# A change to a kernel

A Trainium2 kernel in raw Bass. Each change is traced through the code before it is run; then its result is given, and at the end why.

## The inputs

The reference program's inputs, by name, type and shape:

~~~text
x: float32 [16, 1024, 512]
ctx_768: float32 [16, 64, 384]
L0_xattn_Wq: float32 [512, 512]
L0_xattn_Wk: float32 [384, 512]
L0_xattn_Wv: float32 [384, 512]
L0_xattn_Wo: float32 [512, 512]
L0_xattn_bo: float32 [512]
L0_ffn_gate_w: bfloat16 [32, 512]
L0_ffn_bias: float32 [32]
L0_ffn_W1: bfloat16 [32, 512, 256]
L0_ffn_W3: bfloat16 [32, 512, 256]
L0_ffn_W2: bfloat16 [32, 256, 512]
L0_ffn_sw1: bfloat16 [256, 512]
L0_ffn_sw3: bfloat16 [256, 512]
L0_ffn_sw2: bfloat16 [512, 256]
~~~

## The kernel

This version passes the check below. Parts that the changes do not touch are left out, as marked.

~~~python
from contextlib import ExitStack
import concourse.bass as bass
from concourse import mybir
F32 = mybir.dt.float32
F32R = mybir.dt.float32r
F16 = mybir.dt.float16
BF16 = mybir.dt.bfloat16
I32 = mybir.dt.int32
U32 = mybir.dt.uint32
ALU = mybir.AluOpType
ACT = mybir.ActivationFunctionType
AX = mybir.AxisListType
P = 128
B, S, D = 16, 1024, 512
SKV, DC = 64, 384
H, DH = 8, 64
KD, KC = D // P, DC // P
PAIRS = H // 2
E, TOP, CAP, I = 32, 4, 512, 256
TOKENS = B * S
TILES = TOKENS // P
# ... lines 22 to 27 left out
EPS = 1e-5
SKIP = float(1 << 20)
MAGIC = 1597463007.0
# ... lines 31 to 50 left out
    def count(self):
        v = self.value()
        return max(v, 0) if isinstance(v, int) else v
class Step:
    def __init__(self, it, s):
        self.it, self.s = it, s
    def at(self, lag, per=1, total=TILES):
        n = Index(self.it, BODY, self.s - lag)
        if n.c % per:
            return None
        n = n // per
        if isinstance(self.it, int) and not 0 <= n.value() < total:
            return None
        return n
    def group(self, lag):
        return self.at(lag, 4, GROUPS)
    def batch(self, lag):
        return self.at(lag, TPB, B)
# ... lines 69 to 76 left out
def build(nc, x, xT, ctxT, wqT, wk, wv, wo, bo, gateT, bias, w1, w3, w2, sw1T, sw3T, sw2T, out):
    x2aug = nc.dram_tensor("x2aug", (TOKENS + PAD, ROW), F32, kind="Internal").ap()
    table = nc.dram_tensor("slot_table", (SLOTS, 1), I32, kind="Internal").ap()
    set_up_and_tokens(nc, x, xT, ctxT, wqT, wk, wv, wo, bo, gateT, bias, sw1T, sw3T, sw2T, out, x2aug, table)
    experts(nc, w1, w3, w2, out, x2aug, table)
def set_up_and_tokens(nc, x, xT, ctxT, wqT, wk, wv, wo, bo, gateT, bias, sw1T, sw3T, sw2T, out, x2aug, table):
    stack = ExitStack()
    with stack:
# ... lines 85 to 92 left out
        wk_sb = sb("wk_sb", [P, KC, H * DH], F32)
        wv_sb = sb("wv_sb", [P, KC, H * DH], F32)
# ... lines 95 to 97 left out
        gate_sb = sb("gate_sb", [P, KD, E], BF16)
        bias_sb = sb("bias_sb", [P, E], F32)
        up_sb = sb("up_sb", [P, KD, 2 * I], BF16)
        down_sb = sb("down_sb", [P, KI, D], F32R)
        ident = sb("ident", [P, P], F32)
        earlier = sb("earlier", [P, P], BF16)
        ones = sb("ones", [P, P], BF16)
        iota_e = sb("iota_e", [P, E], F32)
        tok = sb("tok", [P, 16], I32)
        xr = sb("xr", [P, 16, D], F32)
        xt = sb("xt", [P, 2, KD, P], F32)
        xt_h = sb("xt_h", [P, 2, KD, P], F32R)
        xt_l = sb("xt_l", [P, 2, KD, P], F32R)
        a_h = sb("a_h", [P, 2, KD, D], F32R)
        a_l = sb("a_l", [P, 2, KD, D], F32R)
# ... lines 113 to 118 left out
        below = sb("below", [P, H, SKV], F32)
        prob = sb("prob", [P, 2, H, SKV], F32)
        pt_h = sb("pt_h", [P, PAIRS, P], F32R)
        pt_l = sb("pt_l", [P, PAIRS, P], F32R)
        top_s = sb("top_s", [P, H], F32)
        sums = sb("sums", [P, H], F32)
        rsum = sb("rsum", [P, H], F32)
        x2 = sb("x2", [P, 2, D], F32)
        x2t_h = sb("x2t_h", [P, 2, KD, 4 * P], F16)
        x2t_l = sb("x2t_l", [P, 2, KD, 4 * P], F16)
# ... lines 129 to 137 left out
        mv2 = sb("mv2", [P, 2], F32)
        nt2 = sb("nt2", [P, 3], F32)
        rs2 = sb("rs2", [P, 1], F32)
        nb2 = sb("nb2", [P, 1], F32)
# ... lines 142 to 149 left out
        before = sb("before", [P, E], BF16)
# ... lines 151 to 158 left out
        slot = sb("slot", [P, 2, 4 * TOP], I32)
        S_ps, TP_ps, O_ps, TX_ps = pb("S_ps"), pb("TP_ps"), pb("O_ps"), pb("TX_ps")
        G_ps, U_ps, PREP_ps, R_ps = pb("G_ps"), pb("U_ps"), pb("PREP_ps"), pb("R_ps")
        logit_ps = R_ps[:, 0:4 * E].rearrange("p (i e) -> p i e", i=4)
# ... lines 163 to 166 left out
        with rawstack:
            zrow = xr[:, 8:10, :].rearrange("p a d -> p (a d)")[:, 0:ROW]
            fill = xr[:, 10, 0:SLOTS // P].bitcast(I32)
            down_raw = xr[:, 11, :].bitcast(BF16).rearrange("p (c d) -> p c d", c=KI)
            bo_raw = xr[0:1, 12, :]
            mean_q = xr[:, 13, 0:PAIRS]
            with nc.Block() as block:
                @block.sync
                def _(sp):
# ... lines 176 to 183 left out
                    sp.dma_start(gate_sb[:, :, :], gateT.rearrange("(c p) e -> p c e", p=P)).then_inc(raw_load, 16)
                    sp.dma_start(bias_sb[:, :], bias).then_inc(raw_load, 16)
# ... lines 186 to 194 left out
                def _(pool):
                    pool.memset(zrow, 0.0).then_inc(set_p, 1)
                    pool.iota(fill.rearrange("p (e c) -> p e c", e=E), [[0, E], [1, CAP // P]], base=TOKENS,
                              channel_multiplier=CAP // P).then_inc(set_p, 1)
                    pool.iota(tok[:, :], [[P, 16]], base=0, channel_multiplier=1).then_inc(set_p, 1)
                    pool.iota(iota_e[:, :], [[1, E]], base=0, channel_multiplier=0, allow_small_or_imprecise_dtypes=True).then_inc(set_p, 1)
# ... lines 201 to 207 left out
                    pool.affine_select(out=ident[:, :], in_=ident[:, :], compare_op=ALU.not_equal, fill=1.0,
                                       base=0, pattern=[[-1, P]], channel_multiplier=1).then_inc(set_p, 1)
                    pool.affine_select(out=earlier[:, :], in_=earlier[:, :], compare_op=ALU.is_ge, fill=1.0,
                                       base=0, pattern=[[-1, P]], channel_multiplier=1).then_inc(set_p, 1)
                @block.vector
                def _(dve):
# ... lines 214 to 217 left out
                    dve.tensor_reduce(mean_q, wqc[:, :, :], AX.X, ALU.add).then_inc(set_v, 1)
                    dve.wait_ge(set_v, 3)
                    dve.tensor_scalar(mean_q, mean_q, 1.0 / D, None, ALU.mult).then_inc(set_v, 1)
# ... lines 221 to 231 left out
        xt_loaded = [sem(f"xt_loaded{t}") for t in range(2)]
        ctx_loaded = sem("ctx_loaded")
        out_stored = [sem(f"out_stored{g}") for g in range(4)]
        x2_stored = [sem(f"x2_stored{t}") for t in range(2)]
        w_stored = [sem(f"w_stored{g}") for g in range(2)]
        scattered = [sem(f"scattered{g}") for g in range(4)]
        xt_hi, xt_lo = sem("xt_hi"), sem("xt_lo")
        scores_done, probs_t_done, o_done = sem("scores_done"), sem("probs_t_done"), sem("o_done")
        x2_t_done, logits_done = sem("x2_t_done"), sem("logits_done")
        max_done, below_done, sum_done, rsum_done = sem("max_done"), sem("below_done"), sem("sum_done"), sem("rsum_done")
        exp_done, pt_hi, x2_done, x2t_hi = sem("exp_done"), sem("pt_hi"), sem("x2_done"), sem("x2t_hi")
        prob_done = sem("prob_done")
        pt_lo, x1_done, x2t_lo = sem("pt_lo"), sem("x1_done"), sem("x2t_lo")
        bn1, agg1, ln1 = sem("bn1"), sem("agg1"), sem("ln1")
        bn2, agg2, ln2 = sem("bn2"), sem("agg2"), sem("ln2")
        prep_done, prep_hi, prep_lo = sem("prep_done"), sem("prep_hi"), sem("prep_lo")
        g_done, u_done = sem("g_done"), sem("u_done")
        g_free, u_free = sem("g_free"), sem("u_free")
        th_done, ht_hi, ht_lo = sem("th_done"), sem("ht_hi"), sem("ht_lo")
        lexp_done, rank_done = sem("lexp_done"), sem("rank_done")
        route_a, route_b = sem("route_a"), sem("route_b")
        joined = sem("joined")
# ... lines 254 to 260 stand in the diff
        x2_tiles = x2aug[0:TOKENS, :].rearrange("(t p) r -> t p r", p=P)
        w_groups = x2aug[0:TOKENS, :].rearrange("(g i p) r -> g p i r", i=4, p=P)
        ctx_batches = ctxT.rearrange("b (c p) j -> b p c j", p=P)
        with nc.Block() as block:
            @block.sync
            def _(sp):
                def step(k):
                    b = k.batch(0)
                    if b is not None:
                        sp.wait_ge(prep_done, (b * 9 - 8).count())
                        sp.dma_start(ctx_sb[:, :, :], ctx_batches[b.value()]).then_inc(ctx_loaded, 16)
                    g = k.group(18)
                    if g is not None:
                        sp.wait_ge(g_free, (g * 4 + 4).count())
                        sp.wait_ge(u_free, (g * 4 + 4).count())
                        r = g % 4
                        sp.dma_start(out_groups[g.value()], xr[:, 4 * r:4 * r + 4, :]).then_inc(out_stored[r], 16)
                    g = k.group(3)
                    if g is not None:
                        r = g % 4
                        sp.wait_ge(out_stored[r], ((g // 4) * 16).count())
                        sp.dma_start(xr[:, 4 * r:4 * r + 4, :], x_groups[g.value()]).then_inc(x_loaded[r], 16)
                    t = k.at(5)
# ... lines 284 to 287 left out
                    g = k.group(17)
# ... lines 289 to 291 left out
                    t = k.at(10)
                    if t is not None:
                        sp.wait_ge(x2_done, (t + 1).count())
                        sp.dma_start(x2_tiles[t.value()][:, 0:D], x2[:, t % 2, :]).then_inc(x2_stored[t % 2], 16)
# ... lines 296 to 298 left out
                for r in range(2):
                    sp.wait_ge(x2_stored[r], TILES // 2 * 16)
                    sp.wait_ge(w_stored[r], GROUPS // 2 * 16)
            @block.tensor
            def _(pe):
                def prep_chunk(b, j):
                    pe.wait_ge(prep_hi, (b * 9 + j + 1).count())
                    if j < KD:
                        for p in range(PAIRS):
                            last = pe.matmul(PREP_ps[:, p * P:(p + 1) * P], wqc[:, p, j * P:(j + 1) * P],
                                             kbd[:, p, :], start=True, stop=True)
                    else:
                        p = j - KD
                        last = pe.matmul(PREP_ps[:, :], vbd[:, p, :], wo_sb[:, p, :], start=True, stop=(p > 0))
                        if p == 0:
                            pe.matmul(PREP_ps[:, :], head0[:, :], bo_hi[:, :], start=False, stop=False)
                            last = pe.matmul(PREP_ps[:, :], head0[:, :], bo_lo[:, :], start=False, stop=True)
                    last.then_inc(prep_done, 1)
                def up_half(bank, w0, g, c):
                    n = 0
                    for kc in range(KD):
                        for part in (x2t_h, x2t_l):
                            last = pe.matmul(bank[:, :], up_sb[:, kc, w0 + c * P:w0 + (c + 1) * P],
                                             part[:, g % 2, kc, :], start=(n == 0), stop=(n == 2 * KD - 1))
                            n += 1
                    return last
                def down_tile(bank, i):
                    n = 0
                    for c in range(KI):
                        for part in (ht_h, ht_l):
                            last = pe.matmul(bank[:, :], part[:, c, i * P:(i + 1) * P], down_sb[:, c, :],
                                             start=(n == 0), stop=(n == 2 * KI - 1))
                            n += 1
                    return last
                def step(k):
                    t = k.at(8)
                    if t is not None:
# ... lines 336 to 343 left out
                        for kc in range(KD):
                            for left, right in ((xt_h, a_h), (xt_h, a_l), (xt_l, a_h)):
                                last = pe.matmul(S_ps[:, :], left[:, t % 2, kc, :], right[:, b % 2, kc, :],
                                                 start=(n == 0), stop=(n == 3 * KD - 1))
                                n += 1
                        last.then_inc(scores_done, 1)
# ... lines 350 to 353 left out
                            prep_chunk(b, s8 - 1)
                    else:
                        b = k.batch(TPB)
                        if b is not None:
                            prep_chunk(b, TPB - 1)
                    g = k.group(16)
                    if g is not None:
                        pe.wait_ge(route_a, (g * ROUTE_A + ROUTE_A).count())
                        pe.wait_ge(route_b, (g * ROUTE_B).count())
                        pe.matmul(rank_ps, earlier[:, :], member[:, :, :], start=True, stop=False)
                        for i in range(3):
                            pe.matmul(rank_ps[:, i + 1:4, :], ones[:, :],
                                      member[:, i:i + 1, :].to_broadcast([P, 3 - i, E]), start=False, stop=False)
                        pe.matmul(rank_ps, ones[:, :], before[:, :].unsqueeze(1).to_broadcast([P, 4, E]),
                                  start=False, stop=True).then_inc(rank_done, 1)
                    t = k.at(9)
                    if t is not None:
                        pe.wait_ge(prob_done, (t + 1).count())
                        pe.wait_ge(pt_hi, t.count())
                        pe.wait_ge(pt_lo, t.count())
                        for p in range(PAIRS):
                            last = pe.transpose(TP_ps[:, p * P:(p + 1) * P],
# ... lines 376 to 395 stand in the diff
                            pe.wait_ge(x2t_hi, (g * 4 + 4).count())
                            pe.wait_ge(x2t_lo, (g * 4 + 4).count())
                            pe.wait_ge(g_free, (g * 4 + c).count())
                            up_half(G_ps, 0, g, c).then_inc(g_done, 1)
                            pe.wait_ge(u_free, (g * 4 + c).count())
                            up_half(U_ps, I, g, c).then_inc(u_done, 1)
                    for j in range(2):
                        g = k.group(16 + j)
                        if g is not None:
                            pe.wait_ge(ht_hi, (g * 2 + 2).count())
                            pe.wait_ge(ht_lo, (g * 2 + 2).count())
                            pe.wait_ge(g_free, (g * 4 + 2 + j).count())
                            down_tile(G_ps, 2 * j).then_inc(g_done, 1)
                            pe.wait_ge(u_free, (g * 4 + 2 + j).count())
                            down_tile(U_ps, 2 * j + 1).then_inc(u_done, 1)
                    t = k.at(9)
                    if t is not None:
                        b = t // TPB
                        if t % TPB == 0:
                            pe.wait_ge(prep_hi, (b * 9 + 9).count())
                            pe.wait_ge(prep_lo, (b * 8 + 8).count())
                        pe.wait_ge(pt_hi, (t + 1).count())
                        pe.wait_ge(pt_lo, (t + 1).count())
                        pe.wait_ge(x1_done, t.count())
                        n = 0
                        for p in range(PAIRS):
                            for left, right in ((pt_h, m_h), (pt_h, m_l), (pt_l, m_h)):
                                last = pe.matmul(O_ps[:, :], left[:, p, :], right[:, b % 2, p, :],
# ... lines 424 to 429 stand in the diff
                        pe.wait_ge(x2t_hi, t.count())
                        pe.wait_ge(x2t_lo, t.count())
                        for kc in range(KD):
                            last = pe.transpose(TX_ps[:, kc * P:(kc + 1) * P], x2[:, t % 2, kc * P:(kc + 1) * P],
                                                ident[:, :])
                        last.then_inc(x2_t_done, 1)
                    b = k.batch(0)
                    if b is not None:
                        pe.wait_ge(ctx_loaded, (b * 16 + 16).count())
                        pe.wait_ge(prep_hi, (b * 9).count())
                        for n, w in enumerate((wk_sb, wv_sb)):
                            for p in range(PAIRS):
                                col = n * PAIRS * SKV + p * SKV
                                for kc in range(KC):
                                    last = pe.matmul(PREP_ps[:, col:col + SKV], w[:, kc, p * P:(p + 1) * P],
                                                     ctx_sb[:, kc, :], start=(kc == 0), stop=(kc == KC - 1))
                        last.then_inc(prep_done, 1)
                steps(pe, step)
            @block.scalar
            def _(act):
                def step(k):
                    b = k.batch(1)
                    if b is not None:
                        act.wait_ge(prep_done, (b * 9 + 1).count())
                        kv = PREP_ps[:, :].rearrange("p (n q j) -> p n q j", n=2, q=PAIRS)
                        for n, (dst, scale) in enumerate(((kbd, DH ** -0.5), (vbd, 1.0))):
                            for h in range(2):
                                r = slice(h * DH, (h + 1) * DH)
                                last = act.activation(dst[r, :, h * SKV:(h + 1) * SKV], kv[r, n], ACT.Copy, scale=scale)
                        last.then_inc(prep_hi, 1)
                    g = k.group(15)
                    if g is not None:
# ... lines 462 to 474 stand in the diff
                        act.wait_ge(o_done, t.count())
                        act.activation(pt_h[:, :, :].rearrange("p a b -> p (a b)"), TP_ps[:, :], ACT.Copy).then_inc(pt_hi, 1)
                    t = k.at(8)
                    if t is not None:
                        g, i = t // 4, t % 4
                        act.wait_ge(below_done, (t + 1).count())
                        act.wait_ge(ln1, ((g + 1) * LN1_OPS).count())
                        act.wait_ge(probs_t_done, (t - 1).count())
                        act.activation(prob[:, t % 2, :, :], below[:, :, :], ACT.Exp,
                                       scale=rs1[:, g % 2, i:i + 1]).then_inc(exp_done, 1)
                    s8 = k.s % TPB
                    b, j = (k.batch(s8), s8 - 1) if s8 else (k.batch(TPB), TPB - 1)
                    if b is not None:
                        act.wait_ge(prep_done, (b * 9 + j + 2).count())
                        act.wait_ge(prep_lo, (b * 8 + j).count())
                        act.activation(prep_full[:, :], PREP_ps[:, :], ACT.Copy)
                        if j < KD:
                            act.wait_ge(scores_done, (b * TPB - TPB).count())
                            dst = a_h[:, b % 2, j, :]
                        else:
                            act.wait_ge(o_done, (b * TPB - TPB).count())
                            dst = m_h[:, b % 2, j - KD, :]
                        act.activation(dst, PREP_ps[:, :], ACT.Copy).then_inc(prep_hi, 1)
                    for c in range(2):
                        g = k.group(14 + c)
                        if g is not None:
                            act.wait_ge(g_done, (g * 4 + c + 1).count())
                            act.wait_ge(u_free, (g * 4 + c).count())
                            act.activation(th[:, :], G_ps[:, :], ACT.Tanh, scale=0.5).then_inc(th_done, 1)
                    t = k.at(7)
                    if t is not None:
# ... lines 506 to 511 stand in the diff
                            act.wait_ge(u_free, (g * 4 + c + 1).count())
                            act.wait_ge(u_done, (g * 4).count())
                            act.activation(ht_h[:, c, :], hid[:, :], ACT.Copy).then_inc(ht_hi, 1)
                    t = k.at(10)
                    if t is not None:
                        g, i = t // 4, t % 4
                        act.wait_ge(x2_t_done, (t + 1).count())
                        act.wait_ge(u_done, (g * 4 - 6).count())
                        act.activation(x2t_h[:, g % 2, :, i * P:(i + 1) * P],
                                       TX_ps[:, :].rearrange("p (c t) -> p c t", c=KD), ACT.Copy).then_inc(x2t_hi, 1)
                steps(act, step)
            @block.gpsimd
            def _(pool):
                def step(k):
                    s8 = (k.s - 1) % TPB
                    b, j = (k.batch(s8 + 1), s8 - 1) if s8 else (k.batch(TPB + 1), TPB - 1)
                    if b is not None:
                        pool.wait_ge(prep_hi, (b * 9 + j + 2).count())
                        hi, lo = (a_h, a_l) if j < KD else (m_h, m_l)
                        pool.tensor_tensor(lo[:, b % 2, j % KD, :], prep_full[:, :], hi[:, b % 2, j % KD, :].bitcast(F32),
                                           ALU.subtract).then_inc(prep_lo, 1)
                    t = k.at(7)
# ... lines 534 to 537 left out
                    t = k.at(8)
                    if t is not None:
                        pool.wait_ge(rsum_done, (t + 1).count())
                        pool.tensor_tensor(prob[:, t % 2, :, :], prob[:, t % 2, :, :],
                                           rsum[:, :].unsqueeze(2).to_broadcast([P, H, SKV]), ALU.mult).then_inc(prob_done, 1)
                    for c in range(2):
                        g = k.group(14 + c)
# ... lines 545 to 548 left out
                    for i in range(4):
                        g = k.group(18 + i)
                        if g is None:
                            continue
                        r = g % 4
                        again = not (isinstance(g.value(), int) and g.value() < 4)
                        if i == 0:
                            pool.wait_ge(slots_ready, (g + 1).count())
                            pool.sem_inc(passed, 1)
                            if again:
                                pool.wait_ge(scattered[r], ((g // 4) * 256).count())
                                pool.sem_inc(passed, 1)
                                pool.tensor_scalar(tok[:, 4 * r:4 * r + 4], tok[:, 4 * r:4 * r + 4], float(BODY * P), None,
                                                   ALU.add).then_inc(tok_ready, 1)
                                pool.wait_ge(tok_ready, (g - 3).count())
                                pool.sem_inc(passed, 1)
                        for q in range(TOP):
                            pool.indirect_dma_start(
                                table, bass.IndirectOffsetOnAxis(ap=slot[:, g % 2, i * TOP + q:i * TOP + q + 1], axis=0),
                                tok[:, 4 * r + i:4 * r + i + 1], None, bounds_check=SLOTS - 1,
                                oob_is_err=False).then_inc(scattered[r], 16)
                steps(pool, step)
                for r in range(4):
# ... lines 572 to 596 stand in the diff
                        dve.wait_ge(o_done, (t + 1).count())
                        x1 = xr[:, t % 16, :]
# ... lines 599 to 634 stand in the diff
                            continue
                        if half == 0:
                            dve.wait_ge(x_loaded[g % 4], ((g // 4) * 16 + 16).count())
# ... lines 638 to 643 stand in the diff
                            dve.bn_aggr(mv1[:, i, :], st1[:, i, :]).then_inc(agg1, 1)
                        if half == 1:
# ... lines 646 to 651 stand in the diff
                            dve.wait_ge(th_done, (g * 2 + c + 1).count())
                            dve.scalar_tensor_tensor(th[:, :], th[:, :], 1.0, G_ps[:, :], ALU.add, ALU.mult).then_inc(g_free, 1)
                        g = k.group(16 + c)
                        if g is not None:
# ... lines 656 to 661 stand in the diff
                        def link(ins):
                            n[0] += 1
                            ins.then_inc(route_a, 1)
                        def sync():
                            dve.wait_ge(route_a, (g * ROUTE_A + n[0]).count())
                        dve.wait_ge(lexp_done, (g + 1).count())
                        link(dve.tensor_scalar(lexp[:, :, :], lexp[:, :, :], 1.0, None, ALU.add))
                        sync()
                        link(dve.reciprocal(score[:, :, :], lexp[:, :, :]))
                        sync()
                        link(dve.tensor_tensor(biased[:, :, :], score[:, :, :],
                                               bias_sb[:, :].unsqueeze(1).to_broadcast([P, 4, E]), ALU.add))
                        dve.wait_ge(route_a, (g * ROUTE_A + n[0]).count())
                        dve.sem_inc(passed, 1)
                        for i in range(4):
                            link(dve.max(best[:, i, :], biased[:, i, :]))
                        dve.wait_ge(route_a, (g * ROUTE_A + n[0]).count())
                        dve.sem_inc(passed, 1)
                        for i in range(4):
                            link(dve.max_index(best_at[:, i, :], best[:, i, :], biased[:, i, :]))
                        sync()
                        link(dve.tensor_copy(best_f[:, :, :], best_at[:, :, 0:TOP]))
                        sync()
                        dve.wait_ge(route_b, (g * ROUTE_B).count())
                        link(dve.tensor_tensor(
# ... lines 687 to 691 left out
                        if not (isinstance(g.value(), int) and g.value() == 0):
                            dve.tensor_reduce(gsum[:, :], member[:, :, :].rearrange("p i e -> p e i"), AX.X, ALU.add).then_inc(joined, 1)
                            dve.wait_ge(joined, (g * 2 - 1).count())
                            dve.tensor_tensor(before[:, :], before[:, :], gsum[:, :], ALU.add).then_inc(joined, 1)
                            dve.wait_ge(joined, (g * 2).count())
                        with nc.allow_low_precision("counts of zero and one are exact"):
                            link(dve.tensor_reduce(member[:, :, :], pick[:, :, :].rearrange("p (i k) e -> p i e k", k=TOP),
                                                   AX.X, ALU.add))
                        assert n[0] == ROUTE_A, n
                    g = k.group(16)
                    if g is not None:
                        n = [0]
                        def link(ins):
                            n[0] += 1
                            ins.then_inc(route_b, 1)
                            dve.wait_ge(route_b, (g * ROUTE_B + n[0]).count())
                        dve.wait_ge(route_a, (g * ROUTE_A + ROUTE_A).count())
                        link(dve.tensor_tensor(wm[:, :, :], member[:, :, :], score[:, :, :], ALU.mult))
                        link(dve.tensor_reduce(wsum[:, :], wm[:, :, :], AX.X, ALU.add))
                        link(dve.tensor_scalar(wsum[:, :], wsum[:, :], 1e-12, None, ALU.max))
                        link(dve.reciprocal(wr[:, :], wsum[:, :]))
                        link(dve.tensor_scalar(wr[:, :], wr[:, :], 0.5, None, ALU.mult))
                        dve.wait_ge(w_stored[g % 2], ((g // 2) * 16).count())
                        dve.tensor_tensor(wfull[:, g % 2], wm[:, :, :], wr[:, :].unsqueeze(2).to_broadcast([P, 4, E]),
                                          ALU.mult).then_inc(w_ready, 1)
                    g = k.group(17)
                    if g is not None:
                        n = [5]
                        def link(ins):
                            n[0] += 1
                            ins.then_inc(route_b, 1)
                            dve.wait_ge(route_b, (g * ROUTE_B + n[0]).count())
                        dve.wait_ge(rank_done, (g + 1).count())
                        link(dve.tensor_tensor(pick[:, :, :].rearrange("p (i k) e -> p i k e", k=TOP),
                                               pick[:, :, :].rearrange("p (i k) e -> p i k e", k=TOP),
                                               rank_ps.unsqueeze(2).to_broadcast([P, 4, TOP, E]), ALU.mult))
                        link(dve.tensor_reduce(pos_k[:, :], pick[:, :, :], AX.X, ALU.add))
                        link(dve.tensor_scalar(over[:, :], pos_k[:, :], float(CAP), SKIP, ALU.is_ge, ALU.mult))
                        link(dve.scalar_tensor_tensor(slot_f[:, :], best_f[:, :, :].rearrange("p i k -> p (i k)"), float(CAP),
                                                      pos_k[:, :], ALU.mult, ALU.add))
                        dve.wait_ge(scattered[(g - 2) % 4], (((g - 2) // 4) * 256 + 256).count())
                        dve.tensor_tensor(slot[:, g % 2, :], slot_f[:, :], over[:, :], ALU.add).then_inc(slots_ready, 1)
                        assert n[0] == ROUTE_B, n
                    for c in range(2):
                        g = k.group(14 + c)
                        if g is not None:
# ... lines 738 to 740 left out
                            dve.tensor_tensor(hid[:, :], th[:, :], U_ps[:, :], ALU.mult).then_inc(u_free, 1)
                        g = k.group(16 + c)
                        if g is not None:
                            o = xr[:, 4 * (g % 4) + 2 * c + 1, :]
                            dve.wait_ge(u_done, (g * 4 + 3 + c).count())
                            dve.scalar_tensor_tensor(o, U_ps[:, :], 0.5, o, ALU.mult, ALU.add).then_inc(u_free, 1)
                    t = k.at(10)
                    if t is not None:
                        g, i = t // 4, t % 4
                        dve.wait_ge(x2t_hi, (t + 1).count())
                        dst = (slice(None), g % 2, slice(None), slice(i * P, (i + 1) * P))
                        dve.tensor_tensor(x2t_l[dst], TX_ps[:, :].rearrange("p (c t) -> p c t", c=KD), x2t_h[dst],
                                          ALU.subtract).then_inc(x2t_lo, 1)
# ... lines 754 to 757 left out
class ExpertStep:
    def __init__(self, it, s):
        self.it, self.s = it, s
    def at(self, lag):
        n = Index(self.it, EBODY, self.s - lag)
        if isinstance(self.it, int) and not 0 <= n.value() < E:
            return None
        return n
# ... lines 766 to 773 left out
def experts(nc, w1, w3, w2, out, x2aug, table):
    stack = ExitStack()
    with stack:
# ... lines 777 to 784 left out
        idx_g = sb("idx_g", [P, 4, CHUNKS], I32)
        idx_s = sb("idx_s", [P, 4, CHUNKS], I32)
        rows = sb("rows", [P, 4, CHUNKS, ROW], F32R)
        up_w = sb("up_w", [P, 4, KD, 2 * I], BF16)
        down_raw = sb("down_raw", [P, 4, KI, D], BF16)
        down_w = sb("down_w", [P, 2, KI, D], F32R)
        xe_h = sb("xe_h", [P, 2, KD, CAP], F16)
        xe_l = sb("xe_l", [P, 2, KD, CAP], F16)
        the = sb("the", [P, 2, CAP], F32)
# ... lines 794 to 817 left out
        with nc.Block() as block:
            @block.sync
            def _(sp):
                def step(k):
                    e = k.at(0)
# ... lines 823 to 835 left out
            def _(pool):
                pool.memset(ident_f[:, :], 0.0).then_inc(ident_p, 1)
                pool.wait_ge(ident_p, 1)
                pool.affine_select(out=ident_f[:, :], in_=ident_f[:, :], compare_op=ALU.not_equal, fill=1.0,
                                   base=0, pattern=[[-1, P]], channel_multiplier=1).then_inc(ident_p, 1)
                def step(k):
                    e = k.at(0)
# ... lines 843 to 852 left out
                    e = k.at(4)
                    if e is not None:
# ... lines 855 to 859 left out
                        for c in range(CHUNKS):
                            pool.indirect_dma_start(
                                out, bass.IndirectOffsetOnAxis(ap=idx_s[:, r, c:c + 1], axis=0),
                                ye[:, e % 2, c, :], None, bounds_check=TOKENS + PAD - 1, oob_is_err=True,
                                compute_op=ALU.add).then_inc(added, 16)
# ... lines 865 to 867 left out
            def _(pe):
                def up_half(bank, e, w0, c):
                    n = 0
                    for kc in range(KD):
                        for part in (xe_h, xe_l):
                            last = pe.matmul(bank[:, :], up_w[:, e % 4, kc, w0 + c * P:w0 + (c + 1) * P],
                                             part[:, e % 2, kc, :], start=(n == 0), stop=(n == 2 * KD - 1))
                            n += 1
                    return last
                def down_chunk(e, i):
                    pe.wait_ge(y_read, (e * CHUNKS + i - 1).count())
                    n = 0
                    for c in range(KI):
                        for part in (he_h, he_l):
                            last = pe.matmul(YE_ps[i % 2][:, :], part[:, e % 2, c, i * P:(i + 1) * P],
                                             down_w[:, e % 2, c, :], start=(n == 0), stop=(n == 2 * KI - 1))
                            n += 1
                    last.then_inc(y_done, 1)
                def step(k):
                    for c in range(KI):
                        e = k.at(2)
# ... lines 889 to 897 left out
                        e = k.at(3)
# ... lines 899 to 905 left out
                    e = k.at(1)
                    if e is not None:
                        pe.wait_ge(gathered[e % 4], ((e // 4) * 64 + 64).count())
                        for i in range(CHUNKS):
                            pe.wait_ge(t_hi, (e * CHUNKS + i - 1).count())
                            pe.wait_ge(t_lo, (e * CHUNKS + i - 1).count())
                            for kc in range(KD):
                                last = pe.transpose(TE_ps[i % 2][:, kc * P:(kc + 1) * P].bitcast(F32R),
                                                    rows[:, e % 4, i, kc * P:(kc + 1) * P], ident_r[:, :])
                            last.then_inc(t_done, 1)
# ... lines 916 to 918 left out
            def _(act):
                act.wait_ge(ident_p, 2)
                act.activation(ident_r[:, :], ident_f[:, :], ACT.Copy).then_inc(ident_ready, 1)
                def step(k):
                    e = k.at(2)
                    if e is not None:
                        for c in range(KI):
                            act.wait_ge(ge_done, (e * 2 + c + 1).count())
                            act.wait_ge(gte_done, (e * 2 + c - 1).count())
                            act.activation(the[:, c, :], GE_ps[c][:, :], ACT.Tanh, scale=0.5).then_inc(the_done, 1)
# ... lines 929 to 935 left out
                    e = k.at(1)
                    if e is not None:
                        for i in range(CHUNKS):
                            act.wait_ge(t_done, (e * CHUNKS + i + 1).count())
                            act.wait_ge(ue_done, (e * 2 - 2).count())
                            act.activation(xe_h[:, e % 2, :, i * P:(i + 1) * P],
                                           TE_ps[i % 2][:, :].rearrange("p (c t) -> p c t", c=KD), ACT.Copy).then_inc(t_hi, 1)
                expert_steps(act, step)
            @block.vector
            def _(dve):
                def weighted(k, i):
                    e = k.at(3)
# ... lines 948 to 953 left out
                    dve.tensor_scalar(ye[:, e % 2, i, :], YE_ps[i % 2][:, :], w, None, ALU.mult).then_inc(y_read, 1)
                def step(k):
                    e = k.at(2)
                    for c in range(KI):
                        if e is not None:
                            dve.wait_ge(the_done, (e * 2 + c + 1).count())
                            dve.wait_ge(hie_done, (e * 2 + c - 1).count())
                            dve.scalar_tensor_tensor(gte[:, c, :], the[:, c, :], 1.0, GE_ps[c][:, :], ALU.add, ALU.mult).then_inc(gte_done, 1)
# ... lines 962 to 964 left out
                            dve.tensor_tensor(hie[:, c, :], gte[:, c, :], UE_ps[c][:, :], ALU.mult).then_inc(hie_done, 1)
# ... lines 966 to 971 left out
                    e = k.at(1)
                    if e is not None:
                        for i in range(CHUNKS):
                            dve.wait_ge(t_hi, (e * CHUNKS + i + 1).count())
                            dst = (slice(None), e % 2, slice(None), slice(i * P, (i + 1) * P))
                            dve.tensor_tensor(xe_l[dst], TE_ps[i % 2][:, :].rearrange("p (c t) -> p c t", c=KD), xe_h[dst],
                                              ALU.subtract).then_inc(t_lo, 1)
                expert_steps(dve, step)
def kernel(**inputs):
# ... lines 981 to 986 left out
    arrays = {
        "x": x,
        "xT": x.reshape(TILES, P, KD, P).transpose(0, 3, 2, 1),
# ... lines 990 to 996 left out
        "bias": np.broadcast_to(plain("L0_ffn_bias"), (P, E)),
# ... lines 998 to 1011 left out
~~~

## The check

Each version is built for the chip and then run in the instruction-level simulator with its race detector on. The run must end, and the outputs must be finite and agree with the reference within bounds. A version can fail by a data race, a semaphore race, a deadlock, NaN or inf, wrong values, a read of memory that it has not written, or a refusal by the build. The simulator fills memory that was never written with NaN and refuses most reads of bytes that still belong to an earlier tile.

## Change 1, to the kernel above

~~~diff
--- before.py
+++ after.py
@@ -254,7 +254,7 @@
         w_ready, slots_ready = sem("w_ready"), sem("slots_ready")
         passed = sem("passed")
         tok_ready = sem("tok_ready")
-        LN1_OPS, LN2_OPS = 12, 11
+        LN1_OPS, LN2_OPS = 12, 13
         ROUTE_A, ROUTE_B = 14, 9
         x_groups = x[0:TOKENS, :].rearrange("(g i p) d -> g p i d", i=4, p=P)
         out_groups = out[0:TOKENS, :].rearrange("(g i p) d -> g p i d", i=4, p=P)
@@ -376,20 +376,6 @@
                                                 prob[:, t % 2, 2 * p:2 * p + 2, :].rearrange("p h j -> p (h j)"),
                                                 ident[:, :])
                         last.then_inc(probs_t_done, 1)
-                    t = k.at(11)
-                    if t is not None:
-                        g, i = t // 4, t % 4
-                        pe.wait_ge(x2t_hi, (t + 1).count())
-                        pe.wait_ge(x2t_lo, (t + 1).count())
-                        if i == 0:
-                            pe.wait_ge(lexp_done, g.count())
-                        n = 0
-                        for kc in range(KD):
-                            for part in (x2t_h, x2t_l):
-                                last = pe.matmul(logit_ps[:, i, :], part[:, g % 2, kc, i * P:(i + 1) * P],
-                                                 gate_sb[:, kc, :], start=(n == 0), stop=(n == 2 * KD - 1))
-                                n += 1
-                        last.then_inc(logits_done, 1)
                     for c in range(2):
                         g = k.group(14 + c)
                         if g is not None:
@@ -424,6 +410,20 @@
                                                  start=(n == 0), stop=(n == 3 * PAIRS - 1))
                                 n += 1
                         last.then_inc(o_done, 1)
+                    t = k.at(11)
+                    if t is not None:
+                        g, i = t // 4, t % 4
+                        pe.wait_ge(x2t_hi, (t + 1).count())
+                        pe.wait_ge(x2t_lo, (t + 1).count())
+                        if i == 0:
+                            pe.wait_ge(lexp_done, g.count())
+                        n = 0
+                        for kc in range(KD):
+                            for part in (x2t_h, x2t_l):
+                                last = pe.matmul(logit_ps[:, i, :], part[:, g % 2, kc, i * P:(i + 1) * P],
+                                                 gate_sb[:, kc, :], start=(n == 0), stop=(n == 2 * KD - 1))
+                                n += 1
+                        last.then_inc(logits_done, 1)
                     t = k.at(10)
                     if t is not None:
                         pe.wait_ge(x2_done, (t + 1).count())
@@ -462,13 +462,6 @@
                         act.wait_ge(logits_done, (g * 4 + 4).count())
                         act.wait_ge(route_a, (g * ROUTE_A).count())
                         act.activation(lexp[:, :, :], logit_ps, ACT.Exp, scale=-1.0).then_inc(lexp_done, 1)
-                    t = k.at(10)
-                    if t is not None:
-                        act.wait_ge(ln2, ((t + 1) * LN2_OPS).count())
-                        act.wait_ge(x2_t_done, (t - 1).count())
-                        act.wait_ge(x2_stored[t % 2], ((t // 2) * 16).count())
-                        act.activation(x2[:, t % 2, :], xr[:, t % 16, :], ACT.Identity, bias=nb2[:, 0:1],
-                                       scale=rs2[:, 0:1]).then_inc(x2_done, 1)
                     t = k.at(9)
                     if t is not None:
                         act.wait_ge(probs_t_done, (t + 1).count())
@@ -506,6 +499,13 @@
                         act.wait_ge(xt_loaded[t % 2], ((t // 2) * 16 + 16).count())
                         act.wait_ge(scores_done, (t - 1).count())
                         act.activation(xt_h[:, t % 2, :, :], xt[:, t % 2, :, :], ACT.Copy).then_inc(xt_hi, 1)
+                    t = k.at(10)
+                    if t is not None:
+                        act.wait_ge(ln2, ((t + 1) * LN2_OPS).count())
+                        act.wait_ge(x2_t_done, (t - 1).count())
+                        act.wait_ge(x2_stored[t % 2], ((t // 2) * 16).count())
+                        act.activation(x2[:, t % 2, :], xr[:, t % 16, :], ACT.Identity, bias=nb2[:, 0:1],
+                                       scale=rs2[:, 0:1]).then_inc(x2_done, 1)
                     for c in range(2):
                         g = k.group(14 + c)
                         if g is not None:
@@ -572,25 +572,40 @@
                     pool.wait_ge(scattered[r], GROUPS // 4 * 256)
             @block.vector
             def _(dve):
-                def inv_std(sem_, base, var, v, a, y, vh=None):
+                def inv_std(sem_, base, var, v, a, y):
                     n = [0]
                     def link(ins):
                         n[0] += 1
                         ins.then_inc(sem_, 1)
                         dve.wait_ge(sem_, (base + n[0]).count())
-                    if vh is not None:
-                        link(dve.tensor_scalar(vh, var, EPS, -0.5, ALU.add, ALU.mult))
                     link(dve.tensor_scalar(v, var, EPS, None, ALU.add))
                     link(dve.tensor_scalar(a.bitcast(I32), v.bitcast(I32), 1, None, ALU.logical_shift_right))
                     link(dve.tensor_scalar(y.bitcast(I32), a.bitcast(I32), -1.0, MAGIC, ALU.mult, ALU.add))
                     for _ in range(3):
-                        if vh is not None:
-                            link(dve.tensor_scalar(a, y, y, vh, ALU.mult, ALU.mult))
-                            link(dve.tensor_scalar(y, a, 1.5, y, ALU.add, ALU.mult))
+                        link(dve.tensor_tensor(a, y, y, ALU.mult))
+                        link(dve.scalar_tensor_tensor(a, a, -0.5, v, ALU.mult, ALU.mult))
+                        link(dve.scalar_tensor_tensor(y, a, 1.5, y, ALU.add, ALU.mult))
+                def ln2_ops(t, first, end):
+                    if t is None:
+                        return
+                    v, a, y = nt2[:, 0:1], nt2[:, 1:2], rs2[:, 0:1]
+                    for n in range(first, end):
+                        dve.wait_ge(agg2, (t + 1).count()) if n == 0 else dve.wait_ge(ln2, (t * LN2_OPS + n).count())
+                        if n == 0:
+                            ins = dve.tensor_scalar(v, mv2[:, 1:2], EPS, None, ALU.add)
+                        elif n == 1:
+                            ins = dve.tensor_scalar(a.bitcast(I32), v.bitcast(I32), 1, None, ALU.logical_shift_right)
+                        elif n == 2:
+                            ins = dve.tensor_scalar(y.bitcast(I32), a.bitcast(I32), -1.0, MAGIC, ALU.mult, ALU.add)
+                        elif n == LN2_OPS - 1:
+                            ins = dve.scalar_tensor_tensor(nb2[:, :], mv2[:, 0:1], -1.0, y, ALU.mult, ALU.mult)
+                        elif n % 3 == 0:
+                            ins = dve.tensor_tensor(a, y, y, ALU.mult)
+                        elif n % 3 == 1:
+                            ins = dve.scalar_tensor_tensor(a, a, -0.5, v, ALU.mult, ALU.mult)
                         else:
-                            link(dve.tensor_tensor(a, y, y, ALU.mult))
-                            link(dve.scalar_tensor_tensor(a, a, -0.5, v, ALU.mult, ALU.mult))
-                            link(dve.scalar_tensor_tensor(y, a, 1.5, y, ALU.add, ALU.mult))
+                            ins = dve.scalar_tensor_tensor(y, a, 1.5, y, ALU.add, ALU.mult)
+                        ins.then_inc(ln2, 1)
                 def step(k):
                     t = k.at(10)
                     if t is not None:
@@ -599,36 +614,42 @@
                         dve.tensor_tensor(x1, x1, O_ps[:, :], ALU.add).then_inc(x1_done, 1)
                         dve.wait_ge(x1_done, (t + 1).count())
                         dve.bn_stats(st2[:, :], x1).then_inc(bn2, 1)
+                    t8 = k.at(8)
+                    if t8 is not None:
+                        heads = S_ps[:, :].rearrange("p (h j) -> p h j", h=H)
+                        dve.wait_ge(scores_done, (t8 + 1).count())
+                        dve.tensor_reduce(top_s[:, :], heads, AX.X, ALU.max).then_inc(max_done, 1)
+                    if t is not None:
                         dve.wait_ge(bn2, (t + 1).count())
                         dve.wait_ge(x2_done, t.count())
                         dve.sem_inc(passed, 1)
                         dve.bn_aggr(mv2[:, :], st2[:, :]).then_inc(agg2, 1)
-                        dve.wait_ge(agg2, (t + 1).count())
-                        inv_std(ln2, t * LN2_OPS, mv2[:, 1:2], nt2[:, 0:1], nt2[:, 1:2], rs2[:, 0:1], nt2[:, 2:3])
-                        dve.scalar_tensor_tensor(nb2[:, :], mv2[:, 0:1], -1.0, rs2[:, :], ALU.mult, ALU.mult).then_inc(ln2, 1)
-                    t8 = k.at(8)
                     if t8 is not None:
                         t = t8
-                        heads = S_ps[:, :].rearrange("p (h j) -> p h j", h=H)
-                        dve.wait_ge(scores_done, (t + 1).count())
-                        dve.tensor_reduce(top_s[:, :], heads, AX.X, ALU.max).then_inc(max_done, 1)
                         dve.wait_ge(max_done, (t + 1).count())
                         dve.wait_ge(exp_done, t.count())
                         dve.tensor_tensor(below[:, :, :], heads, top_s[:, :].unsqueeze(2).to_broadcast([P, H, SKV]),
                                           ALU.subtract).then_inc(below_done, 1)
+                    t10 = k.at(10)
+                    ln2_ops(t10, 0, 1)
                     t = k.at(9)
                     if t is not None:
                         dve.wait_ge(pt_hi, (t + 1).count())
                         dve.tensor_tensor(pt_l[:, :, :].rearrange("p a b -> p (a b)"), TP_ps[:, :],
                                           pt_h[:, :, :].rearrange("p a b -> p (a b)").bitcast(F32),
                                           ALU.subtract).then_inc(pt_lo, 1)
+                    ln2_ops(t10, 1, 2)
                     if t8 is not None:
                         t = t8
                         dve.wait_ge(exp_done, (t + 1).count())
                         dve.tensor_reduce(sums[:, :], prob[:, t % 2, :, :], AX.X, ALU.add).then_inc(sum_done, 1)
+                        ln2_ops(t10, 2, 3)
                         dve.wait_ge(sum_done, (t + 1).count())
                         dve.wait_ge(prob_done, t.count())
                         dve.reciprocal(rsum[:, :], sums[:, :]).then_inc(rsum_done, 1)
+                    else:
+                        ln2_ops(t10, 2, 3)
+                    ln2_ops(t10, 3, 4)
                     for half in range(2):
                         g = k.group(5 + half)
                         if g is None:
@@ -638,6 +659,7 @@
                         for i in (2 * half, 2 * half + 1):
                             dve.wait_ge(agg1, (g * 4 + i - 3).count())
                             dve.bn_stats(st1[:, i, :], xr[:, 4 * (g % 4) + i, :]).then_inc(bn1, 1)
+                            ln2_ops(t10, 4 + i % 2, 5 + i % 2)
                         for i in (2 * half, 2 * half + 1):
                             dve.wait_ge(bn1, (g * 4 + i + 1).count())
                             dve.sem_inc(passed, 1)
@@ -646,6 +668,9 @@
                             dve.wait_ge(agg1, (g * 4 + 4).count())
                             dve.wait_ge(exp_done, (g * 4 - 4).count())
                             inv_std(ln1, g * LN1_OPS, mv1[:, :, 1], nt1[:, 0, :], nt1[:, 1, :], rs1[:, g % 2, :])
+                    if k.s % 4 not in (1, 2) or k.group(5) is None and k.group(6) is None:
+                        ln2_ops(t10, 4, 6)
+                    ln2_ops(t10, 6, 7)
                     for c in range(2):
                         g = k.group(14 + c)
                         if g is not None:
@@ -656,6 +681,7 @@
                             o = xr[:, 4 * (g % 4) + 2 * c, :]
                             dve.wait_ge(g_done, (g * 4 + 3 + c).count())
                             dve.scalar_tensor_tensor(o, G_ps[:, :], 0.5, o, ALU.mult, ALU.add).then_inc(g_free, 1)
+                    ln2_ops(t10, 7, LN2_OPS)
                     g = k.group(15)
                     if g is not None:
                         n = [0]
~~~

### Trace

1. Hunks in order.
- `LN2_OPS` goes from 11 to 13; it scales the `ln2` waits.
- PE: the logits block, `k.at(11)`, moves from before the up and down matmuls to after the `O_ps` matmuls. It touches `logit_ps` (in `R_ps`), `x2t_h/l`, `lexp_done` and `logits_done`.
- ACT: the x2 block, `k.at(10)`, moves from before `pt_h` to after `xt_h`. It touches `x2`, `xr`, `nb2`, `rs2`, `ln2` and `x2_done`.
- DVE: `inv_std` loses `vh`. A new `ln2_ops(t, first, end)` issues the second norm's chain in pieces, on `nt2`, `rs2`, `nb2`, `mv2` and `ln2`.
- DVE step: max moves before `bn_aggr`, and the `ln2_ops` pieces sit among `below`, `pt_l`, `sums`, `rsum`, `bn_stats` and the G combine.

2. Count of `ln2` increments. Ops 0, 1 and 2 are the start value; ops 3 to 11 are three rounds of n%3 = 0, 1, 2; op 12 is `nb2`. That makes 13.
Pieces: 0, 1, 2, 3, then 4 and 5, then 6, then 7 to 12. Op 2 runs in exactly one branch of `if t8 is not None`.
For ops 4 and 5, `k.group(5)` is live at s%4 = 1 with i = 0, 1, giving 4 and 5. `k.group(6)` is live at s%4 = 2 with i = 2, 3, giving 4 and 5 again.
Other residues, or both groups out of range at the tail, take `ln2_ops(t10, 4, 6)`. No trip issues them twice or drops them. ACT's `(t + 1) * LN2_OPS` is met exactly by `nb2`.

3. Arithmetic. Round: a = y·y; a = (a·-0.5)·v; y = (a+1.5)·y. This is the Newton step without `vh`. For `inv_std` the default branch was already this form, so `ln1` keeps 3 + 9 = 12 = `LN1_OPS`. Operands are [P,1] SBUF columns of types used before. Values hold.

4. Do the chain buffers have hazards? VectorE needs a wait for a same-engine read after write; the Trainium skill says its DRAIN does not make this safe. Op n waits `ln2 >= t*13+n`, which is op n-1's increment, and op 0 waits `agg2`.
Reuse: `bn_aggr` waits `x2_done >= t`, so ACT has read `nb2` and `rs2` of t-1, and ACT had itself waited for all 13 ops of t-1. So `mv2`, `nt2`, `rs2` and `nb2` are free. `st2` of t-1 was read before `agg2` of t-1, which DVE waited for. Each semaphore here has one incrementing engine, with increments in order. These close.

5. Deadlock from the moved x2 in ACT? In step s DVE waits, before finishing `ln2`, on `pt_hi(s-9)`, `exp_done(s-8)`, and at group 14+c on `th_done`. ACT issues pt_h, exp and tanh all before x2 now.
Tanh waits `g_done` from PE's up half in step s, which needs x2t up to t = 4g+3, made by step 4g+13, before 4g+14. The down tiles need `ht_hi` from step 4g+15. PE's `O_ps` matmuls wait `pt_hi` and `pt_lo`, both ahead of the G combine in DVE.
`xt_h` waits `scores_done >= t-1`, step s-1's scores. x2 thus waits only on work that needs nothing of this x2, and no cycle appears.

6. Deadlock from the moved logits? At t = 4g (step 4g+11) they wait `lexp_done >= g`. That lexp is early in the same ACT step and needs logits of t = 4g-1, from step 4g+10. Nobody waits in step s for the step's logits: lexp comes at 4g+15, after t = 4g+3 at 4g+14. Closed.

7. Is the old `x2t` slot still read by late logits? ACT overwrites a slot after `u_done >= 4g-6`, the second up half of group g-2, in step 4g+7. The last logits of that group are in step 4g+6, earlier on PE, which completes matmuls in order. Closed.

8. Who else uses the logits' bank? `logit_ps = R_ps[:, 0:4 * E]` takes 128 of 512 columns. The eight `pb` tensors account for the eight banks. The definition of `rank_ps` is left out; the printed allocation shows seven banks with other whole-bank or 512-column uses and `R_ps` sliced to a quarter, so `rank_ps` belongs in the rest of `R_ps`.
The Trainium skill says a TensorE write and a VectorE read of one bank and quadrant collide, disjoint columns included. So logits writes must be ordered against DVE's read of `rank_ps` at group 17.

9. The order before the change, for rank group g. PE writes rank in step 4g+16; DVE reads it in step 4g+17, after `rank_done`. The logits near it:
- Step 4g+16 and step 4g+17 (t = 4g+6): these preceded PE's `down_tile(G_ps, 2 * j).then_inc(g_done, 1)` with j = 1 in step 4g+17. DVE's loop waits there, `dve.wait_ge(g_done, (g * 4 + 3 + c).count())` with c = 1, ahead of the rank read. So they were finished.
- Step 4g+18 (t = 4g+7): waits `x2t_lo >= 4g+8`, which DVE increments at the end of step 4g+17, after the rank read had been waited for through `route_b`.

10. The same after the change, with g = 0. In step 17 PE now runs: down tiles j = 1 with `g_done` to 4, then `O_ps` for t = 8, then logits for t = 6 into columns 64 to 95 of `R_ps`.
DVE in step 17 waits `g_done >= 4`, combines, runs `ln2_ops(t10, 7, LN2_OPS)`, waits `rank_done >= 1` (step 16), and issues the multiply that reads `rank_ps`. Is the logits write before that read? `g_done` 4 is now raised before the logits, `rank_done` is from step 16, and `u_done` is waited only later in DVE's step. The waits on `scores_done`, `pt_hi` and `exp_done` reach nothing past the logits.

11. Is the read before the write? The logits wait `x2t_hi` and `x2t_lo >= 7`, from t = 6, raised in step 16, and i = 2 so no lexp wait. The preceding `O_ps` matmuls wait `pt_lo >= 9`, which DVE raises early in step 17, and `x1_done >= 8`. Neither reaches the rank read, which comes later in step 17. So neither direction is ordered.
Step 16's logits remain safe, since they precede step 17's down tile on PE. The pair recurs for every g whose step 4g+17 carries live logits.

12. Are the two near in time? After `pt_lo`, PE does the twelve `O_ps` matmuls and then eight small logits matmuls. DVE after `pt_lo` does the sums, bn_stats, the chain with its waits, and the G combine, then the rank read. Both streams take several operations from the same release point, so an overlap is plausible, and no wait excludes it.

13. The other accesses to that bank: lexp's read in step 4g+15 precedes that step's logits through `lexp_done`, and precedes rank through `route_a`. Those stay closed.

14. Weighing: the chain split, counts and engine orders hold. The moved logits lose the `g_done` edge that kept them off the bank while DVE reads the ranks. The forecast is a PSUM bank conflict between PE's logits write and DVE's rank read, first in step 17. The reservation is the unseen `rank_ps` line and whether the detector flags disjoint columns that no wait orders.

Verdict before the run: it fails with a data race (chance of passing: 14 in 100).

### Result

The version failed with a data race.

~~~text
PsumBankConflict: PSUM bank conflict (core 0): DVE READ(R_ps) and the earlier PE WRITE(R_ps) both use PSUM bank 7, partitions 0-31, and nothing orders them: the earlier instruction is PE instruction #521 and engine DVE is only synchronized with PE instructions through #497.
Prior Instruction I-1437 :  PE Matmult out=[dt.float32@R_ps_set+64:[[512, 128], [1, 32]]] in=[dt.bfloat16@gate_sb_set+96:[[128, 128], [1, 32]], dt.float16@x2t_l_set+3840:[[4096, 128], [1, 128]]] start_tensor_calc=False stop_tensor_calc=True tile_size=(128, 128) tile_position=(0, 0)  update:S[logits_done]++1
Current Instruction I-7842 : DVE TensorTensor wait:S[rank_done]>=1 out=[dt.float32@pick_set:[[512, 128], [1, 512]]] in=[dt.float32@pick_set:[[512, 128], [1, 512]], dt.float32@R_ps_set+128:[[512, 128], [32, 4], [0, 4], [1, 32]]] op=AluOpType.mult  update:S[route_b]++1
~~~

## Trying a fix

Steps 10 and 11 of the trace found it: PE #521 writes R_ps+64, the t = 6 logits, while DVE reads R_ps+128 at rank_done >= 1, synchronized only through PE #497. The i = 2 logits must wait on PE until route_b shows that read finished.

~~~diff
--- before.py
+++ after.py
@@ -418,4 +418,6 @@
                         if i == 0:
                             pe.wait_ge(lexp_done, g.count())
+                        if i == 2:
+                            pe.wait_ge(route_b, (g * ROUTE_B - 3).count())
                         n = 0
                         for kc in range(KD):
~~~

The rank multiply of group g-1 is its sixth route_b link, so 9(g-1)+6 = 9g-3; for t = 6 that is 6. DVE's next increment waits for that one, so the count has no semaphore race. The new risk is deadlock, but DVE reaches the multiply needing from PE only g_done from the down tiles and earlier work, all ahead of the wait. The logits keep their new place. Left-out waits and a second hidden fault remain the reservation. Chance of passing: 88 in 100.

The patched version passed the check.

The pass confirms that the `i == 2` wait on `route_b` orders the logits after DVE's rank read and that this check finds no second fault; the patched version was not run on a chip. The patch cures the fault and keeps every part of the change. It gives up overlap of that logits tile, and the PE work behind it, with the rank read. DVE could instead wait on `logits_done` before the multiply, with a guard for the last group.

## Why change 1 failed

The rule goes by bank and quadrant, so disjoint columns do not help: PE's write and DVE's read of one PSUM bank need an order in one direction or the other. It stands in the Trainium skill's PSUM page.

Before the change the order was write first: the logits stood ahead of the G down tiles, matmuls complete in program order, and DVE's wait on `g_done` therefore covered them.

A chip would be harmed whenever the two overlap: that page gives `PSUM_COLLISION` and wrong data for the reader.

The trace in hindsight. Steps 9 to 11 decided it, and they hold: step 9 named the edge that the old order gave, and steps 10 and 11 showed that neither direction was ordered any more.

Step 8 placed `rank_ps` in `R_ps` by inference, its line being left out; the message's DVE operand confirms it. Step 14's doubt whether disjoint columns count is settled by the message. The trace named no second fault, and the patched version keeps the split chain, the new `LN2_OPS`, the moved ACT block and the new place of the logits.

To carry over. When a matmul block moves on PE past an instruction that increments a semaphore, list which reads and writes on other engines that increment ordered against the block, including those of other columns in the same PSUM bank and quadrant.
